# A change to a kernel

A Trainium2 kernel in raw Bass. Each change is traced through the code before it is run; then its result is given, and at the end why.

## The inputs

From the reference program:

~~~python
kernel_name = 'mk_perceiver_d1_seqx_r4_670a15'
~~~

The reference program's inputs, by name, type and shape:

~~~text
x: float32 [4, 256, 256]
ctx_1024: float32 [4, 4096, 256]
L0_xattn_w1_w: float32 [256, 256]
L0_xattn_w1_b: float32 [256]
L0_xattn_w2_w: float32 [256, 512]
L0_xattn_w2_b: float32 [256]
L0_attn_q_w: float32 [256, 256]
L0_attn_q_b: float32 [256]
L0_attn_k_w: float32 [256, 256]
L0_attn_k_b: float32 [256]
L0_attn_v_w: float32 [256, 256]
L0_attn_v_b: float32 [256]
L0_attn_o_w: float32 [256, 256]
L0_attn_o_b: float32 [256]
L0_ffn_gate_w: float32 [8, 256]
L0_ffn_wg: float32 [8, 1024, 256]
L0_ffn_wu: float32 [8, 1024, 256]
L0_ffn_wd: float32 [8, 256, 1024]
~~~

## The kernel

This version passes the check below. Parts that the changes do not touch are left out, as marked.

~~~python
import concourse.bass as bass
from concourse import mybir
from contextlib import ExitStack
F32 = mybir.dt.float32
F32R = mybir.dt.float32r
I32 = mybir.dt.int32
BF16 = mybir.dt.bfloat16
ALU = mybir.AluOpType
ACT = mybir.ActivationFunctionType
X_AXIS = mybir.AxisListType.X
P = 128
BATCH, NTOK, D = 4, 256, 256
KEYS = 4096
TOK = BATCH * NTOK
TILES = TOK // P
TPB = NTOK // P
DUOS = TILES // 2
DC = D // P
KT = KEYS // P
BANK = 512
# ... lines 21 to 23 left out
PAIR = 2
# ... lines 25 to 29 left out
UNITS = [(t, hc) for t in range(2) for hc in range(DC)]
# ... lines 31 to 34 left out
WORK = [(b, u) for b in range(BATCH) for u in range(len(UNITS))]
LOOK = 3
GROUP0 = [GROUPS * n for n in range(len(WORK) + 1)]
E, INNER, TOPK = 8, 1024, 2
IC = INNER // P
MAT = D * INNER // P
SLOT_TILES = (TOK * TOPK + E * (P - 1)) // P
# ... lines 42 to 44 left out
EVEN = SLOT_TILES + SLOT_TILES % 2
PLACES = 4
SPARE = P
PICKS = TOPK * TILES
WARM = 5
WARM_SCORES = 3
KEPT = STRIPS * HEADS * QUAD
FILLS = ["queries", "keys", "values"]
GATE_MEAN, GATE_CENTRED = 1, 3
LAST_ROOT, LAST_NORM, LAST_TURN, LAST_BIAS = 2, 3, 4, 5
LAST_ROWS = [(0, 2), (2, 4), (4, 6), (6, 7), (7, 8)]
ROWS_BANK = [7, 7, 1, 2, 3]
# ... lines 57 to 63 stand in the diff
FIRST_AT, SECOND_AT = [1, 2, 3, 5], [4, 6, 7, 8]
ROOT_FIRST, ROOT_SECOND = [0, 1, 2, 4], [3, 5, 6, 7]
ACT_EVICTS = CHUNKS - 1
NORM_SECOND = 5
RAW, SPLIT, VALS = 6, 3, 6
ON_POOL = [[], [2, 4, 6], [2, 4, 6], [2, 4, 6]]
TURN_FREE = [14, 16, 12]
# ... lines 71 to 77 stand in the diff
AHEAD = 4
# ... lines 79 to 84 stand in the diff
    with stack:
        def sb(name, cols, dt=F32):
            return stack.enter_context(nc.sbuf_tensor(name, [P, cols], dt))
        def sem(name):
            return stack.enter_context(nc.semaphore(name))
        x3_dram = nc.dram_tensor("normed_rows", [TOK + SPARE, D], F32).ap()
        sum_dram = nc.dram_tensor("sums_by_token", [TOK + SPARE, D], F32).ap()
        region_a = sb("region_a", 2 * KT * D)
        region_s = sb("region_s", TPB * KEYS)
        region_w = sb("region_w", RAW * DC * BANK)
# ... lines 95 to 109 left out
        _, pT_f, _, headsT_f = cut(region_s, [TILES * D, 4 * BANK, DC * TOK, DC * TOK])
# ... lines 111 to 115 left out
        x3n_f, place_row_f, place_prob_f, _, xrT_f, place_tile_f, _ = cut(
            region_s, [TILES * D, PICKS * P // 2, PARTS * PICKS * EVEN // 2, PICKS * P // 2 - PARTS * PICKS * EVEN // 2,
                       DC * TOK, PARTS * PICKS * EVEN // 2, DC * TOK - PARTS * PICKS * EVEN // 2])
        x3n = x3n_f.rearrange("p (t d) -> p t d", t=TILES)
        place_row = place_row_f.bitcast(BF16).rearrange("p (i r) -> p i r", i=PICKS)
        xrT = xrT_f.rearrange("p (c n) -> p c n", c=DC)
# ... lines 122 to 126 left out
        xr_t = sb("residual", TILES * D)
        xr = xr_t[:, :].rearrange("p (t d) -> p t d", t=TILES)
# ... lines 129 to 132 left out
        def two_parts(name, cols):
            return [stack.enter_context(nc.sbuf_tensor(f"{name}_{part}", [P, cols], F32R)) for part in ("high", "low")]
# ... lines 135 to 142 left out
        w_hi, w_lo = [t[:, 0:RING * DC * BANK].rearrange("p (r c n) -> p r c n", r=RING, c=DC) for t in wide_parts]
# ... lines 144 to 148 left out
        gate = sb("centred_gate", DC * E)[:, :].rearrange("p (c e) -> p c e", c=DC)
# ... lines 150 to 154 left out
        tile_of_token = sb("tile_of_token", PICKS * PAIR, BF16)[:, :].rearrange("p (i a) -> p i a", a=PAIR)
        each_tile = sb("each_tile", EVEN, BF16)[:, :]
# ... lines 157 to 163 left out
        earlier, ones = sb("earlier", P, BF16), sb("ones", P, BF16)
# ... lines 165 to 167 left out
        bn = sb("ln_stats", TILES * 6)[:, :].rearrange("p (t s) -> p t s", t=TILES)
        mv = sb("ln_mean_var", TILES * 2)[:, :].rearrange("p (t s) -> p t s", t=TILES)
        sd, shift = sb("ln_sd", TILES), sb("ln_shift", TILES)
        rstd = sb("ln_rstd", TILES)
# ... lines 172 to 184 left out
        less_top = sb("logits_below_top", TILES * E)[:, :].rearrange("p (t e) -> p t e", t=TILES)
        level = sb("level_with_top", TILES * E)[:, :].rearrange("p (t e) -> p t e", t=TILES)
        nth = sb("choices", TOPK * BLOCKS * E, BF16)[:, :].rearrange("p (n t e) -> p n t e", n=TOPK, t=BLOCKS)
        top = [sb(f"top{n}", TILES) for n in range(TOPK)]
        winner = [sb(f"winner{n}", TILES) for n in range(TOPK)]
        behind, gsum = sb("behind", TILES), sb("gate_sum", TILES)
        lower_i = sb("lower_i", E * (E + 1))[:, :].rearrange("p (e f) -> p e f", e=E)
        weighed = sb("weighed", E * (E + 1))[:, :].rearrange("p (e f) -> p e f", e=E)
        past_first = sb("past_first", TILES * E)[:, :].rearrange("p (t e) -> p t e", t=TILES)
        started = sb("started", E * E)[:, :].rearrange("p (e f) -> p e f", e=E)
        picked_f = sb("picked", TOPK * TILES * E)[:, :]
        picked = picked_f.rearrange("p (n t e) -> p n t e", n=TOPK, t=TILES)
        late_mask, pairs_f = picked_f, late_rows.rearrange("p t d -> p (t d)")[:, 0:P]
        prob, prob_rest = sb("prob", PICKS), sb("prob_rest", PICKS)
        slot, row_i = sb("slot", PICKS, I32), sb("row_i", PICKS, I32)
        row_of_pick, tile_of_pick = [sb(name, PICKS * PAIR, BF16)[:, :].rearrange("p (i a) -> p i a", a=PAIR) for name in ("row_of_pick", "tile_of_pick")]
        prob_parts = sb("prob_parts", PARTS * PICKS * PAIR, BF16)[:, :].rearrange("p (v i a) -> p v i a", v=PARTS, a=PAIR)
        place_tile = place_tile_f.bitcast(BF16).rearrange("p (i v j) -> p i v j", i=PICKS, v=PARTS)
        place_prob = place_prob_f.bitcast(BF16).rearrange("p (i v j) -> p i v j", i=PICKS, v=PARTS)
        beside = sb("spare_or_none", SLOT_TILES)
        weight = sb("weights", SLOT_TILES)
# ... lines 206 to 211 left out
        psum = stack.enter_context(nc.psum_tensor("psum", [P, 8 * BANK], F32))
        bank = [psum[:, n * BANK:(n + 1) * BANK] for n in range(8)]
# ... lines 214 to 235 left out
        proj_done, proj_out = sem("proj_done"), sem("proj_out")
# ... lines 237 to 243 left out
        heads_ready = sem("heads_ready")
        shifted = [sem(f"shifted{b}") for b in range(BATCH)]
        p2c_done, heads_added, sd3_ready, rstd3_ready = sem("p2c_done"), sem("heads_added"), sem("sd3_ready"), sem("rstd3_ready")
        p3_done, p3_act = sem("p3_done"), sem("p3_act")
        gate_centred, behind_scaled = sem("gate_centred"), sem("behind_scaled")
# ... lines 249 to 251 left out
        probs_placed, weights_found = sem("probs_placed"), sem("weights_found")
# ... lines 253 to 255 left out
        tokens_ready, owner_ready = sem("tokens_ready"), sem("owner_ready")
# ... lines 257 to 259 left out
        xg_turned, xgT_high, xgT_ready = sem("xg_turned"), sem("xgT_high"), sem("xgT_ready")
        high_ready, low_ready = sem("high_ready"), sem("low_ready")
        g_done, u_done = sem("g_done"), sem("u_done")
        silu_ready, hid_ready = sem("silu_ready"), sem("hid_ready")
# ... lines 264 to 284 left out
        def group_of(k):
            j, g = divmod(k, 2 * DC)
            return w_up[j % UPS].rearrange("p (g c n) -> p g c n", g=2 * DC, c=DC)[:, g]
# ... lines 288 to 311 left out
        def _(sp):
# ... lines 313 to 359 left out
            def load_up(j):
                n = j % UPS
                rows = expert_of(up_weights, j)
                if j >= UPS:
                    sp.wait_ge(low_ready, (j - UPS + 1) * 4)
# ... lines 365 to 380 left out
            for b in range(BATCH):
                sp.wait_ge(proj_out, FILL_ORDER.index((b, 2)) + 1)
                sp.dma_start(v_wide[0:WIN, b * STRIPS + 1], v_wide[WIN:P, b * STRIPS]).then_inc(shifted[b], 16)
                sp.dma_start(v_wide[WIN:P, b * STRIPS + 1], v_wide[0:WIN, b * STRIPS + 2]).then_inc(shifted[b], 16)
            sp.wait_ge(local_done, len(WORK))
# ... lines 386 to 390 left out
            begin_sums(0, TILES // 2, 2)
            store_rows(0)
            sp.wait_ge(localpv_done, len(WORK))
# ... lines 394 to 396 left out
            begin_sums(TILES // 2, TILES, len(LAST_ROWS))
# ... lines 398 to 411 left out
        def _(pool):
# ... lines 413 to 429 left out
            nc.gpsimd.iota(tile_of_token.rearrange("p (n t) a -> p n t a", n=TOPK), pattern=[[0, TOPK], [P, TILES], [0, PAIR]], base=0,
# ... lines 431 to 455 left out
            nc.gpsimd.iota(each_tile, pattern=[[P, EVEN]], base=0, channel_multiplier=0,
# ... lines 457 to 488 left out
            def root(rows, at, done):
                two = slice(2 * rows, 2 * rows + 2)
                pool.wait_ge(var_ready, at)
                nc.gpsimd.tensor_tensor(sd[:, two], mv[:, two, 1], eps_c[:, :].broadcast_to([P, 2]), ALU.add).then_inc(sd_ready, 1)
# ... lines 493 to 495 left out
            def root_second(b):
                two = slice(2 * b, 2 * b + 2)
                root(b, SECOND_AT[b], ROOT_SECOND[b])
                nc.gpsimd.tensor_tensor(shift[:, two], mv[:, two, 0], rstd[:, two], ALU.mult).then_inc(shifting, 1)
                pool.wait_ge(shifting, b + 1)
                nc.gpsimd.tensor_tensor(shift[:, two], zeros[:, 0:2], shift[:, two], ALU.subtract).then_inc(bias2_ready, 1)
            def rows_biased(b):
# ... lines 503 to 506 left out
                nc.gpsimd.tensor_tensor(part, part, obr[:, :].rearrange("p (a d) -> p a d", a=1).broadcast_to([P, TPB, D]),
                                        ALU.add).then_inc(biased, 1)
            def add_b2(b):
# ... lines 510 to 512 left out
                nc.gpsimd.tensor_tensor(part, part, b2r[:, :].rearrange("p (a d) -> p a d", a=1).broadcast_to([P, TPB, D]),
                                        ALU.add).then_inc(b2_added, 1)
            highs = PAIRS - len(HIGH_ACT)
            for b in range(BATCH):
# ... lines 517 to 520 left out
                for ch in ON_POOL[b]:
                    pool.wait_ge(ctxT_high, b * CHUNKS + ch + 1)
                    nc.gpsimd.tensor_tensor(ctxT_lo[:, split_of(b, ch)], raw[(b * CHUNKS + ch) % RAW], ctxT_hi[:, split_of(b, ch)].bitcast(F32),
                                            ALU.subtract).then_inc(ctxT_low_pool, 1)
# ... lines 525 to 530 left out
                for g in range(PAIRS):
# ... lines 532 to 537 left out
                    if g % 2 == 0:
                        pool.wait_ge(val_high, b * highs + g + 1 - sum(h < g for h in HIGH_ACT))
                        nc.gpsimd.tensor_tensor(val_lo[:, at], part, val_hi[:, at].bitcast(F32), ALU.subtract).then_inc(val_low_pool, 1)
# ... lines 541 to 548 left out
            def root_last(s):
# ... lines 550 to 552 left out
                nc.gpsimd.tensor_tensor(sd[:, part], mv[:, part, 1], eps_c[:, :].broadcast_to([P, count]), ALU.add).then_inc(sd3_ready, 1)
                pool.wait_ge(sd3_ready, s + 1)
                nc.gpsimd.tensor_tensor(rstd[:, part], sd[:, part], minus_half[:, :].broadcast_to([P, count]), ALU.pow).then_inc(rstd3_ready, 1)
            for n, (b, u) in enumerate(WORK):
                pool.wait_ge(inv_ready, n + 1)
                nc.gpsimd.tensor_tensor(local[u], local[u], over_keys(hinv[:, u, :]), ALU.mult).then_inc(normed, 1)
# ... lines 559 to 562 left out
                if n == GATE_CENTRED:
                    pool.wait_ge(heads_ready, GATE_MEAN + 1)
                    nc.gpsimd.tensor_tensor(gate, gwT, gate_mean[:, :].rearrange("p (a e) -> p a e", a=1).broadcast_to([P, DC, E]),
                                            ALU.subtract).then_inc(gate_centred, 1)
                if n == LAST_BIAS:
                    rows_biased(BATCH - 1)
            pool.indirect_dma_start(out=xg[AHEAD - 1], out_offset=None, in_=up_weights.rearrange("e m p (a n) -> (e m p a) n", n=D),
                                    in_offset=bass.IndirectOffsetOnAxis(ap=spare_i[:, 0:1], axis=0)).then_inc(spare_gathered, 16)
            root_last(2)
            for s in range(3, len(LAST_ROWS)):
                root_last(s)
                pool.wait_ge(rstd3_ready, s + 1)
# ... lines 575 to 582 stand in the diff
                    pool.wait_ge(xgT_ready, j - AHEAD + 1)
                pool.indirect_dma_start(
                    out=xg[n], out_offset=None,
                    in_=x3_dram, in_offset=bass.IndirectOffsetOnAxis(ap=token[:, j:j + 1], axis=0)).then_inc(xg_loaded[n], 16)
            def store_results(j):
                n = j % 2
                pool.wait_ge(y_ready, j + 1)
                if j == 0:
                    pool.wait_ge(sums_begun, 32)
                if j > 0:
                    pool.wait_ge(y_stored[1 - n], 16 * ((j - 1) // 2 + 1))
                    pool.wait_ge(paused, j)
                nc.gpsimd.tensor_tensor(pool_pause[:, 0:1], zeros[:, 0:1], zeros[:, 0:1], ALU.add).then_inc(paused, 1)
                pool.indirect_dma_start(
                    out=sum_dram, out_offset=bass.IndirectOffsetOnAxis(ap=token[:, j:j + 1], axis=0),
                    in_=yt[n], in_offset=None, compute_op=ALU.add).then_inc(y_stored[n], 16)
            pool.wait_ge(rstd3_ready, len(LAST_ROWS))
            pool.wait_ge(behind_ready, 1)
            nc.gpsimd.tensor_tensor(behind[:, :], behind[:, :], rstd[:, :], ALU.mult).then_inc(behind_scaled, 1)
# ... lines 602 to 604 left out
            pool.wait_ge(tokens_ready, 1)
# ... lines 606 to 614 left out
            for n in range(SLOT_TILES - ADDED):
                pool.indirect_dma_start(
                    out=back[n], out_offset=None,
                    in_=sum_dram, in_offset=bass.IndirectOffsetOnAxis(ap=token[:, ADDED + n:ADDED + n + 1], axis=0)).then_inc(rows_back[n], 16)
            def scatter_out(j, rows):
                pool.indirect_dma_start(
                    out=out_rows, out_offset=bass.IndirectOffsetOnAxis(ap=token[:, j:j + 1], axis=0),
# ... lines 622 to 629 left out
        def _(act):
# ... lines 631 to 658 left out
            for i in range(BATCH // 2):
                for n in range(2):
                    b = i * 2 + n
                    def ctx_out(ch):
# ... lines 663 to 666 left out
                        elif b > 0:
# ... lines 668 to 702 left out
                    for g in range(PAIRS):
# ... lines 704 to 711 left out
                        elif g % 2 == 1 and k + 1 < PIECES:
# ... lines 713 to 719 left out
            def project_out(b, f):
                act.wait_ge(proj_done, FILL_ORDER.index((b, f)) + 1)
                cols = slice(b * NTOK, (b + 1) * NTOK)
                for c in range(DC):
# ... lines 724 to 726 left out
                    elif f == 1:
# ... lines 728 to 733 left out
                last.then_inc(proj_out, 1)
            def local_softmax(n):
                b, u = WORK[n]
                act.wait_ge(less_max, n + 1)
                nc.scalar.activation(local[u], local[u], ACT.Exp, scale=float(DH) ** -0.5).then_inc(local_exp, 1)
            def local_evict(n):
                b, u = WORK[n]
# ... lines 741 to 744 left out
            def local_out(n):
                b, u = WORK[n]
# ... lines 747 to 752 left out
                last.then_inc(heads_ready, 1)
            def rows_turned3(s):
                t0, t1 = LAST_ROWS[s]
                act.wait_ge(p3_done, s + 1)
                copy(xrT[:, :, t0 * P:t1 * P], bank[ROWS_BANK[s]][:, 0:DC * (t1 - t0) * P].rearrange("p (c n) -> p c n", c=DC)).then_inc(p3_act, 1)
            def high(k):
                if k >= RING:
                    j, g = divmod(k - RING, 2 * DC)
                    act.wait_ge((g_done, u_done)[g // 2], j * 2 + g % 2 + 1)
                copy(w_hi[:, k % RING], group_of(k)).then_inc(high_ready, 1)
# ... lines 763 to 767 left out
            for n in range(len(WORK)):
                local_evict(n)
                if n > 0:
                    local_out(n - 1)
                if n + LOOK < len(WORK):
                    local_softmax(n + LOOK)
                if n == LAST_TURN:
                    rows_turned(BATCH - 1)
                if n in FILL_AT:
# ... lines 777 to 785 stand in the diff
            act.wait_ge(up_loaded[0], 16)
            high(0)
            high(1)
            def tile_step(j):
                n = j % 2
# ... lines 791 to 796 stand in the diff
                if j + 1 < SLOT_TILES:
                    act.wait_ge(up_loaded[(j + 1) % UPS], 16 * ((j + 1) // UPS + 1))
                    high(4 * j + 4)
                if j > 0:
                    tile_hidT(j - 1, 1 - n)
                if j + 1 < SLOT_TILES:
                    high(4 * j + 5)
                    high(4 * j + 6)
            def tile_hidT(j, n):
# ... lines 806 to 816 left out
        def _(dve):
            step = [0]
            def then(ins):
                step[0] += 1
                ins.then_inc(dve_step, 1)
                dve.wait_ge(dve_step, step[0])
            def statistics(two):
                for t in two:
                    last = nc.vector.bn_stats(bn[:, t, :], xr[:, t, :])
                then(last)
# ... lines 827 to 829 left out
            def normalise(s, rows=None):
                two = slice(2 * s, 2 * s + 2)
                if s == 0:
                    dve.wait_ge(sd_ready, FIRST_AT[s])
                    then(nc.vector.reciprocal(rstd[:, two], sd[:, two]))
                else:
                    dve.wait_ge(rstd_ready, ROOT_FIRST[s])
                for t in rows or range(2 * s, 2 * s + 2):
                    nc.vector.tensor_scalar(xn[s][:, t - 2 * s, :], xr[:, t, :], mv[:, t, 0:1], rstd[:, t:t + 1],
                                            ALU.subtract, ALU.mult).then_inc(xn_ready, 1)
# ... lines 840 to 842 left out
            def key_sides():
                dve.wait_ge(third_loaded, 16)
                then(nc.vector.tensor_reduce(side[:, :], head_rows[:, :].rearrange("p (j a) -> p a j", a=SIDES), axis=X_AXIS, op=ALU.add))
                for a in range(SIDES):
                    for c in range(DC):
                        nc.vector.tensor_tensor(kb_side[a][:, c:c + 1], kbc[:, c:c + 1], side[:, a:a + 1], ALU.mult).then_inc(sides_ready, 1)
                dve.wait_ge(sides_ready, SIDES * DC)
            def first_queries():
                dve.wait_ge(proj_done, 1)
                for c in range(DC):
                    last = nc.vector.tensor_scalar(qT[:, c, 0:NTOK], bank[2][:, c * NTOK:(c + 1) * NTOK], qbc[:, c:c + 1], None, ALU.add)
                last.then_inc(proj_out, 1)
            def first_keys():
                dve.wait_ge(proj_done, 2)
                for a in range(SIDES):
                    for c in range(DC):
                        last = nc.vector.tensor_scalar(k_side[:, a, c, 0:NTOK], bank[3][:, c * NTOK:(c + 1) * NTOK], kbc[:, c:c + 1], side[:, a:a + 1],
                                                       ALU.add, ALU.mult)
                last.then_inc(proj_out, 1)
            def first_values():
# ... lines 863 to 866 left out
                last.then_inc(proj_out, 1)
            def local_max(n):
                b, u = WORK[n]
                dve.wait_ge(local_done, n + 1)
                nc.vector.tensor_reduce(hmax[:, u, :], seen_scores(), axis=X_AXIS, op=ALU.max).then_inc(row_max, 1)
# ... lines 872 to 874 left out
                nc.vector.tensor_tensor(by_quad(local[u]), seen_scores(), by_quad(over_keys(hmax[:, u, :])),
                                        ALU.subtract).then_inc(less_max, 1)
            def local_sum(n):
                b, u = WORK[n]
                dve.wait_ge(local_exp, n + 1)
                nc.vector.tensor_reduce(hsum[:, u, :], local[u], axis=X_AXIS, op=ALU.add).then_inc(row_sum, 1)
                dve.wait_ge(row_sum, n + 1)
                nc.vector.reciprocal(hinv[:, u, :], hsum[:, u, :]).then_inc(inv_ready, 1)
            for i in range(BATCH // 2):
                for n in range(2):
                    b = i * 2 + n
                    def ctx_low(b, ch):
                        at = b * CHUNKS + ch
                        dve.wait_ge(ctxT_high, at + 1)
                        nc.vector.tensor_tensor(ctxT_lo[:, at % SPLIT], raw[at % RAW], ctxT_hi[:, at % SPLIT].bitcast(F32),
                                                ALU.subtract).then_inc(ctxT_low_dve, 1)
                    def value_low(g):
                        if g in HIGH_ACT:
                            dve.wait_ge(val_high_act, b * len(HIGH_ACT) + HIGH_ACT.index(g) + 1)
# ... lines 894 to 896 left out
                        nc.vector.tensor_tensor(val_lo[:, at], ctx_sb[n][:, g * PAIR:(g + 1) * PAIR, :], val_hi[:, at].bitcast(F32),
                                                ALU.subtract).then_inc(val_low_dve, 1)
                    def outputs(b):
                        dve.wait_ge(fused_done, b + 1)
                        dve.wait_ge(b2_added, b + 1)
                        for t in range(TPB):
                            part = xr[:, b * TPB + t, :]
                            last = nc.vector.scalar_tensor_tensor(out=part, in0=bank[6 + t][:, 0:D], scalar=linv[:, t:t + 1], in1=part,
                                                                  op0=ALU.mult, op1=ALU.add)
                        last.then_inc(rest_added, 1)
                        dve.wait_ge(rest_added, b + 1)
                        for t in range(TPB):
                            part = xr[:, b * TPB + t, :]
                            last = nc.vector.tensor_tensor(part, part, bank[6 + t][:, D:2 * D], ALU.add)
# ... lines 911 to 914 left out
                    def queries_low(b):
                        for kc in range(DC):
                            dve.wait_ge(queries_high, b * DC + kc + 1)
                            last = nc.vector.scalar_tensor_tensor(out=bf_lo[:, b % 2, kc], in0=bank[2 + kc][:, 0:NTOK],
                                                                  scalar=b1c[:, kc:kc + 1], in1=bf_hi[:, b % 2, kc].bitcast(F32),
                                                                  op0=ALU.add, op1=ALU.subtract)
# ... lines 921 to 926 left out
                    for ch in range(CHUNKS):
# ... lines 928 to 930 left out
                        if b == 0 and ch < ACT_EVICTS:
                            dve.wait_ge(scores_out, (ch + 1) * TPB + FIRST)
                            both = region_s[:, :].rearrange("p (t k) -> p t k", t=TPB)[:, :, ch * BANK:(ch + 1) * BANK]
                            then(nc.vector.tensor_reduce(cmax[:, :, ch], both, axis=X_AXIS, op=ALU.max))
                        for t in range(TPB if b > 0 or ch >= ACT_EVICTS else 0):
                            dve.wait_ge(scores_done, b * (CHUNKS * TPB) + (ch * TPB + t + 1) + FIRST)
                            nc.vector.tensor_scalar(scores[t][:, ch * BANK:(ch + 1) * BANK], score_bank(ch, t), float(D) ** -0.5, LOWEST, ALU.mult, ALU.max,
                                                    accum_out=cmax[:, t, ch:ch + 1]).then_inc(scores_out, 1)
                            if ch == CHUNKS - 1:
                                dve.wait_ge(scores_out, b * (CHUNKS * TPB) + ch * TPB + t + 1 + FIRST)
                                nc.vector.tensor_reduce(nmax[:, t:t + 1], cmax[:, t, :], axis=X_AXIS, op=ALU.max, negate=True).then_inc(max_ready, 1)
# ... lines 942 to 949 left out
                    def probs_low(g):
                        dve.wait_ge(probsT_high, b * PAIRS + g + 1)
                        nc.vector.tensor_tensor(pT_lo[:, g % 2], probs_bank(g).rearrange("p (k n) -> p k n", k=PAIR), pT_hi[:, g % 2].bitcast(F32),
                                                ALU.subtract).then_inc(probsT_ready, 1)
                    for g in range(PAIRS):
# ... lines 955 to 962 left out
                        if b < 2 and g in LATE_NORM:
                            at = (b + 2) * TPB + LATE_NORM.index(g)
# ... lines 965 to 976 left out
                    then(nc.vector.tensor_reduce(lsum[:, :], lpart, axis=X_AXIS, op=ALU.add))
                    then(nc.vector.reciprocal(linv[:, :], lsum[:, :]))
# ... lines 979 to 985 left out
            def output(s):
# ... lines 987 to 990 left out
                nc.vector.tensor_tensor(part, part, bank[ROWS_BANK[s]][:, 0:(t1 - t0) * D].rearrange("p (t d) -> p t d", t=t1 - t0),
                                        ALU.add).then_inc(heads_added, 1)
                dve.wait_ge(heads_added, s + 1)
                statistics(range(t0, t1))
            def normalise_rows(s):
                dve.wait_ge(rstd3_ready, s + 1)
                for t in range(*LAST_ROWS[s]):
                    nc.vector.tensor_scalar(x3n[:, t, :], xr[:, t, :], mv[:, t, 0:1], rstd[:, t:t + 1],
                                            ALU.subtract, ALU.mult).then_inc(x3_ready[s], 1)
# ... lines 1000 to 1002 left out
            for n in range(len(WORK)):
                if n + 1 < len(WORK):
# ... lines 1005 to 1007 left out
                if n + LOOK < len(WORK):
                    local_max(n + LOOK)
                if n == 0:
                    statistics(range(TILES - TPB, TILES))
            def low(k):
                dve.wait_ge(high_ready, k + 1)
                nc.vector.tensor_tensor(w_lo[:, k % RING], group_of(k), w_hi[:, k % RING].bitcast(F32), ALU.subtract).then_inc(low_ready, 1)
            output(2)
            normalise_rows(0)
            normalise_rows(1)
            output(3)
# ... lines 1019 to 1025 stand in the diff
            for n in range(TOPK):
                left = (seen, less_top)[n]
                then(nc.vector.tensor_reduce(top[n][:, :], left, axis=X_AXIS, op=ALU.max))
                then(nc.vector.tensor_tensor(level, left, over_e(top[n]), ALU.is_equal))
                then(nc.vector.tensor_tensor(level, level, ranked, ALU.mult))
                then(nc.vector.tensor_reduce(winner[n][:, :], level, axis=X_AXIS, op=ALU.max))
                nc.vector.tensor_tensor(nth[:, n, 0:TILES, :], ranked, over_e(winner[n]), ALU.is_equal).then_inc(picks_ready, 1)
                dve.wait_ge(picks_ready, n + 1)
                if n == 0:
                    then(nc.vector.scalar_tensor_tensor(out=less_top, in0=nth[:, 0, 0:TILES, :], scalar=LOWEST, in1=seen, op0=ALU.mult, op1=ALU.add))
            nc.vector.tensor_tensor(behind[:, :], top[1][:, :], top[0][:, :], ALU.subtract).then_inc(behind_ready, 1)
            dve.wait_ge(ranks_done, 1)
            counts = bank[5][:, TILES * E:BLOCKS * E]
            ranks = bank[5][:, 0:TILES * E].rearrange("p (t e) -> p t e", t=TILES)
            def over_t(cols):
                return cols.rearrange("p (a e) -> p a e", a=1).broadcast_to([P, TILES, E])
            then(nc.vector.tensor_tensor(started, counts.rearrange("p (e a) -> p e a", a=1).broadcast_to([P, E, E]),
                                         steps[:, :].rearrange("p (a k) -> p a k", a=1).broadcast_to([P, E, E]), ALU.is_gt))
            nc.vector.tensor_tensor(level, ranks, over_t(first_slot[:, :]), ALU.add)
            then(nc.vector.tensor_reduce(need[:, 0:E], started, axis=X_AXIS, op=ALU.add))
            then(nc.vector.tensor_tensor(weighed, need[:, :].rearrange("p (a f) -> p a f", a=1).broadcast_to([P, E, E + 1]), lower_i, ALU.mult))
            then(nc.vector.tensor_reduce(more_at[:, :], weighed, axis=X_AXIS, op=ALU.add))
            then(nc.vector.scalar_tensor_tensor(out=past_first, in0=ranks, scalar=float(P), in1=over_t(more_at[:, :]), op0=ALU.is_ge, op1=ALU.mult))
            then(nc.vector.tensor_tensor(level, level, past_first, ALU.add))
            for n in range(TOPK):
                last = nc.vector.tensor_tensor(picked[:, n], level, nth[:, n, 0:TILES, :], ALU.mult)
            then(last)
            with nc.allow_low_precision(reason="one whole number below 4096 and zeros"):
                then(nc.vector.tensor_reduce(slot[:, :], picked.rearrange("p n t e -> p (n t) e"), axis=X_AXIS, op=ALU.add))
            then(nc.vector.tensor_scalar(row_i[:, :], slot[:, :], P - 1, None, ALU.bitwise_and))
            def twice(cols):
                return cols.rearrange("p (i a) -> p i a", a=1).broadcast_to([P, PICKS, PAIR])
            nc.vector.tensor_tensor(tile_of_pick, twice(slot[:, :]), twice(row_i[:, :]), ALU.subtract)
            then(nc.vector.tensor_copy(row_of_pick, twice(row_i[:, :])))
            def pairs(cols, n):
                return cols.rearrange("p i (h a) -> p i h a", a=PAIR) if len(cols.shape) == 3 else cols.rearrange(
                    "p (i h a) -> p i h a", i=1, a=PAIR).broadcast_to([P, n, cols.shape[1] // PAIR, PAIR])
            def per_pick(cols, n):
                return cols.rearrange("p i (h a) -> p i h a", h=1).broadcast_to([P, cols.shape[1], n // PAIR, PAIR])
            is_tile = pairs(place_tile[:, :, 0], PICKS)
            then(nc.vector.tensor_tensor(is_tile, pairs(each_tile, PICKS), per_pick(tile_of_pick, EVEN), ALU.is_equal))
            nc.vector.tensor_scalar(place_tile[:, :, 1], place_tile[:, :, 0], row_number[:, :], None, ALU.mult)
            nc.vector.tensor_tensor(pairs(place_tile[:, :, 2], PICKS), is_tile, per_pick(tile_of_token, EVEN), ALU.mult).then_inc(tiles_placed, 1)
            for n in range(PLACES):
                part = slice(n * PICKS // PLACES, (n + 1) * PICKS // PLACES)
                nc.vector.tensor_tensor(pairs(place_row[:, part], PICKS), pairs(row_numbers, PICKS // PLACES), per_pick(row_of_pick[:, part], P),
                                        ALU.is_equal).then_inc(places_ready, 1)
            dve.wait_ge(gate_exp, 1)
            then(nc.vector.tensor_scalar(gsum[:, :], behind[:, :], 1.0, None, ALU.add))
            then(nc.vector.reciprocal(prob[:, 0:TILES], gsum[:, :]))
            then(nc.vector.tensor_tensor(prob[:, TILES:PICKS], behind[:, :], prob[:, 0:TILES], ALU.mult))
            dve.wait_ge(inverse_done, 1)
# ... lines 1078 to 1091 stand in the diff
                dve.wait_ge(xg_turned, j + 1)
                nc.vector.tensor_copy(xgT_hi[:, n], bank[7][:, 0:DC * P]).then_inc(xgT_high, 1)
                dve.wait_ge(xgT_high, j + 1)
                nc.vector.tensor_tensor(xgT_lo[:, n], bank[7][:, 0:DC * P], xgT_hi[:, n].bitcast(F32), ALU.subtract).then_inc(xgT_ready, 1)
            def tile_hid(j, n, half):
                dve.wait_ge(silu_ready, j * 2 + half + 1)
                dve.wait_ge(u_done, j * 2 + half + 1)
                cols = slice(half * BANK, (half + 1) * BANK)
                return nc.vector.tensor_tensor(hid[n][:, cols], silu[n][:, cols], bank[2 + half], ALU.mult)
            def tile_y(j, n):
                dve.wait_ge(y_done, j + 1)
                if j == 0:
                    dve.wait_ge(tokens_ready, 2)
                if j > 1:
                    dve.wait_ge(y_stored[n], 16 * (j // 2))
                if j < SLOT_TILES - 1:
                    nc.vector.tensor_scalar(yt[n], bank[6][:, 0:D], weight[:, j:j + 1], None, ALU.mult).then_inc(y_ready, 1)
                else:
                    dve.wait_ge(shared_added, 1)
# ... lines 1111 to 1122 stand in the diff
                elif j + 1 < SLOT_TILES:
                    low(4 * j + 4)
                    tile_xgT(j + 1, 1 - n)
                tile_hid(j, n, 0)
                if j + 1 < SLOT_TILES:
                    low(4 * j + 5)
# ... lines 1129 to 1134 stand in the diff
                if j == SLOT_TILES - 1:
                    dve.wait_ge(tokens_turned, 1)
                    nc.vector.tensor_scalar(same, bank[7][:, 0:P], before_last[:, :], None, ALU.is_equal).then_inc(same_found, 1)
                if j > 0:
                    tile_y(j - 1, 1 - n)
                if j == 1:
                    then(nc.vector.tensor_tensor(begun, more_start, more_at[:, 1:E].rearrange("p (a e) -> p a e", a=1).broadcast_to([P, MORE, E - 1]),
                                                 ALU.is_ge))
                    with nc.allow_low_precision(reason="a count up to 7"):
                        nc.vector.tensor_reduce(owner[:, :], begun, axis=X_AXIS, op=ALU.add).then_inc(owner_ready, 1)
            dve.wait_ge(y_ready, ADDED + 1)
            dve.wait_ge(rows_back[0], 16)
            nc.vector.tensor_tensor(back[0], yt[ADDED % 2], back[0], ALU.add).then_inc(rows_added, 1)
            dve.wait_ge(rows_back[1], 16)
            dve.wait_ge(shared_done, 1)
            nc.vector.tensor_tensor(back[1], back[1], bank[7][:, 0:D], ALU.add).then_inc(shared_added, 1)
            tile_y(SLOT_TILES - 1, 0)
        @block.tensor
        def _(pe):
# ... lines 1154 to 1195 left out
            def local_score(n):
                b, u = WORK[n]
# ... lines 1198 to 1220 left out
            for i in range(BATCH // 2):
                for n in range(2):
# ... lines 1223 to 1294 left out
                    for g in range(PAIRS):
# ... lines 1296 to 1299 left out
                        if b == BATCH - 1 and g == 4:
                            pe.wait_ge(proj_out, 1)
                            project(0, 2, bank[2])
                    if b + 1 == BATCH:
                        pe.wait_ge(masks_ready, 1 + TPB)
                        pe.wait_ge(proj_out, len(FILLS))
# ... lines 1306 to 1309 left out
            def local_turn(n, g):
                b, u = WORK[n]
# ... lines 1312 to 1317 left out
            def local_weigh(n):
                b, u = WORK[n]
                t, hc = UNITS[u]
                if n > 0:
                    pe.wait_ge(heads_ready, n)
                else:
                    pe.wait_ge(x1_ready, BATCH + FIRST)
                if t == 0:
                    pe.wait_ge(proj_out, FILL_ORDER.index((b, 2)) + 1)
                else:
                    pe.wait_ge(shifted[b], 32)
                if n == GATE_MEAN:
                    for c in range(DC):
                        nc.tensor.matmul(mean_sum, even_share[:, :], gwT[:, c, :], start=c == 0, stop=c == DC - 1)
                for strip, lo, hi in ([(0, 0, P)] if t == 0 else [(1, 0, WIN), (2, WIN, P)]):
                    for g in range(GROUPS):
                        at = GROUP0[n] + g
                        pe.wait_ge(localT_ready, at + 1)
                        for k, h in blocks(u, g):
                            last = nc.tensor.matmul(bank[6][k * QUAD:(k + 1) * QUAD, lo:hi], v_wide[:, b * STRIPS + strip, hc * HPC + h, :],
                                                    pT[:, at % 4, k, lo:hi], start=g == 0, stop=g == GROUPS - 1)
                last.then_inc(localpv_done, 1)
            def project_next(b, f):
                pe.wait_ge(x2T_ready, b + 1)
                if (b, f) != (1, 0):
                    pe.wait_ge(proj_out, FILL_ORDER.index((b, f)))
# ... lines 1344 to 1346 left out
                    pe.wait_ge(heads_added, 2)
                project(b, f, bank[7])
            local_score(1)
            pe.wait_ge(x1_ready, BATCH + FIRST)
            project_next(1, 0)
            local_score(2)
            project_next(1, 1)
            def output_rows(s):
                pe.wait_ge(heads_ready, ROWS_HEADS[s])
# ... lines 1356 to 1362 stand in the diff
                for t in range(t0, t1):
                    for c in range(DC):
                        last = nc.tensor.matmul(bank[ROWS_BANK[s]][:, (t - t0) * D:(t - t0 + 1) * D], headsT[:, c, t * P:(t + 1) * P],
                                                owT[:, c, :], start=c == 0, stop=c == DC - 1)
                last.then_inc(p2c_done, 1)
            def rows_turn3(s):
# ... lines 1369 to 1377 stand in the diff
                last.then_inc(p3_done, 1)
            def logits(s):
# ... lines 1380 to 1386 stand in the diff
                if n + LOOK < len(WORK):
                    if WORK[n + LOOK][1] == 0:
                        pe.wait_ge(proj_out, FILL_ORDER.index((WORK[n + LOOK][0], 1)) + 1)
                    local_score(n + LOOK)
# ... lines 1391 to 1400 stand in the diff
                if n in FILL_AT:
                    project_next(*FILL_AT[n])
                if n in ROWS_AT:
                    output_rows(ROWS_AT[n])
# ... lines 1405 to 1418 stand in the diff
            logits(4).then_inc(p3_done, 1)
            def keep_warm(times):
                for _ in range(times):
                    nc.tensor.matmul(bank[7][:, 0:D], zeros[:, 0:P], zeros[:, 0:D], start=True, stop=True)
            for n in range(TOPK):
                keep_warm(WARM_ROUTED[n])
                pe.wait_ge(picks_ready, n + 1)
                ranks = bank[5][:, 0:BLOCKS * E].rearrange("p (t e) -> p t e", t=BLOCKS)
                nc.tensor.matmul(ranks, earlier[:, :], nth[:, n], start=n == 0, stop=False)
                for t in range(TILES):
                    last = nc.tensor.matmul(ranks[:, t + 1:], ones[:, :], nth[:, n, t:t + 1, :].broadcast_to([P, TILES - t, E]),
                                            start=False, stop=n == TOPK - 1 and t == TILES - 1)
            last.then_inc(ranks_done, 1)
            keep_warm(WARM_ROUTED[2])
            pe.wait_ge(tiles_placed, 1)
            for i in range(PICKS):
                pe.wait_ge(places_ready, i * PLACES // PICKS + 1)
                nc.tensor.matmul(bank[6][:, 0:2 * EVEN], place_row[:, i, :], place_tile[:, i, 0:2].rearrange("p v j -> p (v j)"),
                                 start=i == 0, stop=False)
# ... lines 1438 to 1448 stand in the diff
                if j > 0:
                    pe.wait_ge(xgT_ready, j)
                for c in range(DC):
                    last = turn(bank[7][:, c * P:(c + 1) * P], xg[n][:, c * P:(c + 1) * P])
                last.then_inc(xg_turned, 1)
            def turn_hid(j, n):
                pe.wait_ge(hid_ready, j + 1)
                if j > 0:
                    pe.wait_ge(hidT_ready, j * 2)
# ... lines 1458 to 1462 left out
            def tile_up(j, n):
                for g in range(2 * DC):
                    pe.wait_ge(low_ready, j * 4 + g + 1)
# ... lines 1466 to 1469 left out
                    elif g == 2 and j > 0:
                        pe.wait_ge(hid_ready, j)
                    for c in range(DC):
                        cols = slice(c * P, (c + 1) * P)
                        parts = ((xgT_hi, w_lo), (xgT_hi, w_hi), (xgT_lo, w_hi))
                        for m, (rows, w) in enumerate(parts):
                            if g == 0 and c == 0 and m == 2:
                                pe.wait_ge(xgT_ready, j + 1)
                            last = nc.tensor.matmul(bank[g], rows[:, n, cols], w[:, (4 * j + g) % RING, c, :],
                                                    start=c == 0 and m == 0, stop=c == DC - 1 and m == len(parts) - 1)
                    last.then_inc((g_done, u_done)[g // 2], 1)
# ... lines 1481 to 1492 left out
                    rows = w_down[n][:, ic * D:(ic + 1) * D]
                    last = nc.tensor.matmul(to[:, 0:D], hidT[n][:, ic * P:(ic + 1) * P], rows,
                                            start=ic == 0, stop=ic == IC - 1)
                    if ic == IC - 1:
                        last.then_inc(y_done, 1)
            keep_warm(WARM_ROUTED[4])
            tile_turn(0)
            for _ in range(WARM_ROUTED[5]):
                nc.tensor.matmul(bank[5][:, 0:D], zeros[:, 0:P], zeros[:, 0:D], start=True, stop=True)
# ... lines 1502 to 1507 stand in the diff
            pe.wait_ge(tokens_wide, 1)
            turn(bank[7][:, 0:P], last_tokens).then_inc(tokens_turned, 1)
            tile_down(SLOT_TILES - 2, 1, range(TPG))
            turn_hid(SLOT_TILES - 1, 0)
            tile_down(SLOT_TILES - 2, 1, range(TPG, IC))
            pe.wait_ge(silu_ready, 2 * SLOT_TILES)
            tile_down(SLOT_TILES - 1, 0, range(TPG), bank[0])
            pe.wait_ge(same_found, 1)
            pe.wait_ge(y_ready, ADDED + 1)
# ... lines 1517 to 1552 left out
~~~

## The check

Each version is built for the chip and then run in the instruction-level simulator with its race detector on. The run must end, and the outputs must be finite and agree with the reference within bounds. A version can fail by a data race, a semaphore race, a deadlock, NaN or inf, wrong values, a read of memory that it has not written, or a refusal by the build. The simulator fills memory that was never written with NaN and refuses most reads of bytes that still belong to an earlier tile.

## Change 1, to the kernel above

~~~diff
--- before.py
+++ after.py
@@ -57,7 +57,7 @@
 ROWS_HEADS = [len(UNITS), 2 * len(UNITS), 3 * len(UNITS), len(WORK) - 2, len(WORK)]
 BLOCKS = TILES + 1
 WARM_ROUTED = [1, 1, 6, 4, 2, 1]
-RING = 3
+RING = 4
 UPS = 3
 SETUP_AT, SETUP_BANK = CHUNKS - 3, [6, 7, 3, 3]
 LATE_STATS, LATE_ROOT, LATE_NORM, LATE_TURN, LATE_COPY = 4, 10, [9, 11], 12, 14
@@ -71,7 +71,8 @@
 PARTS = 3
 FILL_AT = {0: (2, 0), 1: (2, 1), 3: (1, 2), 6: (3, 0), 7: (3, 1), 8: (2, 2), 11: (3, 2)}
 ROWS_AT = {5: 0, 10: 1}
-TURNS_AT = {12: 0, 13: 1}
+TURNS_AT = {9: 0, 12: 1}
+LOGITS_AT = {11: 0, 14: 1}
 ROOTS_AT = {8: 0, 13: 1}
 FILL_ORDER = [(0, 0), (0, 1), (0, 2), (1, 0), (1, 1)] + list(FILL_AT.values())
 HIGH_ACT = [5, 9, 13]
@@ -79,6 +80,7 @@
 EPS = 1e-5
 LOWEST = -3.0e38
 MASKED = -1.0e30
+LOGITS0 = 2 * P
 FIRST = 1
 def perceiver(nc, x, ctx, ctx_cols, first_weights, w2_b, second_weights, third_weights, o_b, up_weights, down_weights, out):
     stack = ExitStack()
@@ -575,8 +577,6 @@
                 for t in range(*LAST_ROWS[s]):
                     nc.gpsimd.tensor_scalar(x3n[:, t, :], xr[:, t, :], mv[:, t, 0:1], rstd[:, t:t + 1],
                                             ALU.subtract, ALU.mult).then_inc(x3_ready[s], 1)
-            pool.wait_ge(high_ready, 1)
-            nc.gpsimd.tensor_tensor(w_lo[:, 0], group_of(0), w_hi[:, 0].bitcast(F32), ALU.subtract).then_inc(low_ready, 1)
             def gather_rows(j):
                 n = j % AHEAD
                 if j >= AHEAD:
@@ -777,9 +777,10 @@
                     project_out(*FILL_AT[n])
                 if n in TURNS_AT:
                     rows_turned3(TURNS_AT[n])
+                if n == len(WORK) - 2:
+                    rows_turned3(2)
                 if n == LAST_NORM:
                     rows_normed(BATCH - 1)
-            rows_turned3(2)
             local_out(len(WORK) - 1)
             for s in range(3, len(LAST_ROWS)):
                 rows_turned3(s)
@@ -791,6 +792,7 @@
                 high(4 * j + 3)
                 if j > 0:
                     act.wait_ge(hid_ready, j)
+                act.wait_ge(g_done, j * 2 + 1)
                 nc.scalar.activation(silu[n][:, 0:BANK], bank[0], ACT.Silu).then_inc(silu_ready, 1)
                 act.wait_ge(g_done, j * 2 + 2)
                 nc.scalar.activation(silu[n][:, BANK:INNER], bank[1], ACT.Silu).then_inc(silu_ready, 1)
@@ -1019,7 +1021,7 @@
             normalise_rows(2)
             output(4)
             dve.wait_ge(p3_done, len(LAST_ROWS) + 1)
-            seen = bank[0][:, 0:TILES * E].rearrange("p (t e) -> p t e", t=TILES)
+            seen = bank[6][:, LOGITS0:LOGITS0 + TILES * E].rearrange("p (t e) -> p t e", t=TILES)
             def over_e(col):
                 return col[:, :].rearrange("p (t a) -> p t a", a=1).broadcast_to([P, TILES, E])
             ranked = priority[:, :].rearrange("p (a e) -> p a e", a=1).broadcast_to([P, TILES, E])
@@ -1078,14 +1080,7 @@
             found = bank[6][:, 0:2 * EVEN].rearrange("p (v j) -> p v j", v=2)[:, :, 0:SLOT_TILES]
             then(nc.vector.tensor_scalar(beside[:, :], found[:, 0], minus_spare[:, :], spare_row[:, :], ALU.mult, ALU.add))
             nc.vector.tensor_tensor(token[:, :], beside[:, :], found[:, 1], ALU.add).then_inc(tokens_ready, 1)
-            then(nc.vector.tensor_copy(prob_parts[:, 0], twice(prob[:, :])))
-            then(nc.vector.tensor_tensor(prob_rest[:, :], prob[:, :], prob_parts[:, 0, :, 0], ALU.subtract))
-            then(nc.vector.tensor_copy(prob_parts[:, 1], twice(prob_rest[:, :])))
-            then(nc.vector.tensor_tensor(prob_parts[:, 2], twice(prob_rest[:, :]), prob_parts[:, 1], ALU.subtract))
-            for v in range(PARTS):
-                last = nc.vector.tensor_tensor(pairs(place_prob[:, :, v], PICKS), is_tile, per_pick(prob_parts[:, v], EVEN), ALU.mult)
-            last.then_inc(probs_placed, 1)
-            dve.wait_ge(low_ready, 1)
+            low(0)
             low(1)
             low(2)
             def tile_xgT(j, n):
@@ -1111,12 +1106,18 @@
                     nc.vector.scalar_tensor_tensor(out=yt[n], in0=bank[0][:, 0:D], scalar=weight[:, j:j + 1], in1=back[1],
                                                    op0=ALU.mult, op1=ALU.add).then_inc(y_ready, 1)
             tile_xgT(0, 0)
-            dve.wait_ge(weights_found, 1)
-            nc.vector.tensor_reduce(weight[:, :], bank[6][:, 0:PARTS * EVEN].rearrange("p (v j) -> p j v", v=PARTS)[:, 0:SLOT_TILES],
-                                    axis=X_AXIS, op=ALU.add).then_inc(tokens_ready, 1)
+            low(3)
+            then(nc.vector.tensor_copy(prob_parts[:, 0], twice(prob[:, :])))
+            then(nc.vector.tensor_tensor(prob_rest[:, :], prob[:, :], prob_parts[:, 0, :, 0], ALU.subtract))
+            then(nc.vector.tensor_copy(prob_parts[:, 1], twice(prob_rest[:, :])))
+            then(nc.vector.tensor_tensor(prob_parts[:, 2], twice(prob_rest[:, :]), prob_parts[:, 1], ALU.subtract))
+            for v in range(PARTS):
+                last = nc.vector.tensor_tensor(pairs(place_prob[:, :, v], PICKS), is_tile, per_pick(prob_parts[:, v], EVEN), ALU.mult)
+            last.then_inc(probs_placed, 1)
             for j in range(SLOT_TILES):
                 n = j % 2
-                low(4 * j + 3)
+                if j > 0:
+                    low(4 * j + 3)
                 if j == 0:
                     tile_xgT(1, 1)
                     low(4)
@@ -1129,6 +1130,10 @@
                 tile_hid(j, n, 1).then_inc(hid_ready, 1)
                 if j + 1 < SLOT_TILES:
                     low(4 * j + 6)
+                if j == 0:
+                    dve.wait_ge(weights_found, 1)
+                    nc.vector.tensor_reduce(weight[:, :], bank[6][:, 0:PARTS * EVEN].rearrange("p (v j) -> p j v", v=PARTS)[:, 0:SLOT_TILES],
+                                            axis=X_AXIS, op=ALU.add).then_inc(tokens_ready, 1)
                 if j == 2:
                     nc.vector.tensor_copy(before_last[:, :], token[:, ADDED:ADDED + 1])
                     nc.vector.tensor_copy(last_tokens, token[:, ADDED + 1:ADDED + 2].broadcast_to([P, P])).then_inc(tokens_wide, 1)
@@ -1356,7 +1361,7 @@
                 if s == 0:
                     pe.wait_ge(x2T_ready, BATCH)
                 elif s == 1:
-                    pe.wait_ge(proj_out, FILL_ORDER.index((2, 2)) + 1)
+                    pe.wait_ge(p3_act, 1)
                 else:
                     pe.wait_ge(less_max, len(WORK))
                 t0, t1 = LAST_ROWS[s]
@@ -1369,9 +1374,9 @@
                 t0, t1 = LAST_ROWS[s]
                 pe.wait_ge(heads_added, s + 1)
                 if s == 0:
+                    pe.wait_ge(proj_out, FILL_ORDER.index((2, 2)) + 1)
+                elif s == 1:
                     pe.wait_ge(proj_out, len(FILL_ORDER))
-                if s == 1:
-                    pe.wait_ge(p3_act, 1)
                 for c in range(DC):
                     for t in range(t0, t1):
                         last = turn(bank[ROWS_BANK[s]][:, (c * (t1 - t0) + t - t0) * P:(c * (t1 - t0) + t - t0 + 1) * P], xr[:, t, c * P:(c + 1) * P])
@@ -1380,7 +1385,7 @@
                 pe.wait_ge(p3_act, s + 1)
                 for t in range(*LAST_ROWS[s]):
                     for c in range(DC):
-                        last = nc.tensor.matmul(bank[0][:, t * E:(t + 1) * E], xrT[:, c, t * P:(t + 1) * P], gate[:, c, :],
+                        last = nc.tensor.matmul(bank[6][:, LOGITS0 + t * E:LOGITS0 + (t + 1) * E], xrT[:, c, t * P:(t + 1) * P], gate[:, c, :],
                                                 start=c == 0, stop=c == DC - 1)
                 return last
             for n in range(len(WORK)):
@@ -1391,10 +1396,14 @@
                 pe.wait_ge(normed, n + 1)
                 local_turn(n, 0)
                 local_turn(n, 1)
+                if n > 0:
+                    if n in LOGITS_AT:
+                        pe.wait_ge(heads_ready, n - 1)
+                        pe.wait_ge(gate_centred, 1)
+                        logits(LOGITS_AT[n])
+                    local_weigh(n - 1)
                 if n == len(WORK) - LOOK:
                     output_rows(2)
-                if n > 0:
-                    local_weigh(n - 1)
                 if n == LAST_TURN:
                     pe.wait_ge(proj_out, FILL_ORDER.index((BATCH - 1, 0)))
                     rows_turn(BATCH - 1)
@@ -1405,14 +1414,12 @@
                 if n in TURNS_AT:
                     rows_turn3(TURNS_AT[n])
                 if n == len(WORK) - 2:
+                    rows_turn3(2)
                     output_rows(3)
-                    pe.wait_ge(gate_centred, 1)
-                    logits(0)
-            rows_turn3(2)
-            logits(1)
+            pe.wait_ge(heads_ready, len(WORK) - 1)
+            logits(2)
             local_weigh(len(WORK) - 1)
             rows_turn3(3)
-            logits(2)
             output_rows(4)
             logits(3)
             rows_turn3(4)
@@ -1438,11 +1445,12 @@
                 last = nc.tensor.matmul(bank[6][:, EVEN:2 * EVEN], place_row[:, i, :], place_tile[:, i, 2], start=False, stop=i == PICKS - 1)
             last.then_inc(inverse_done, 1)
             keep_warm(WARM_ROUTED[3])
-            pe.wait_ge(probs_placed, 1)
-            for i in range(PICKS):
-                last = nc.tensor.matmul(bank[6][:, 0:PARTS * EVEN], place_row[:, i, :], place_prob[:, i].rearrange("p v j -> p (v j)"),
-                                        start=i == 0, stop=i == PICKS - 1)
-            last.then_inc(weights_found, 1)
+            def place_weights():
+                pe.wait_ge(probs_placed, 1)
+                for i in range(PICKS):
+                    last = nc.tensor.matmul(bank[6][:, 0:PARTS * EVEN], place_row[:, i, :], place_prob[:, i].rearrange("p v j -> p (v j)"),
+                                            start=i == 0, stop=i == PICKS - 1)
+                last.then_inc(weights_found, 1)
             def tile_turn(j):
                 n = j % AHEAD
                 pe.wait_ge(xg_loaded[n], 16 * (j // AHEAD + 1))
@@ -1502,6 +1510,10 @@
             for j in range(SLOT_TILES):
                 n = j % 2
                 tile_up(j, n)
+                if j == 0:
+                    place_weights()
+                if j == 1:
+                    pe.wait_ge(tokens_ready, 2)
                 if 0 < j < SLOT_TILES - 1:
                     tile_down(j - 1, 1 - n)
             pe.wait_ge(xgT_ready, SLOT_TILES)
~~~

### Trace

1. The hunks in order:
- `RING` 3→4: slots of `w_hi`, `w_lo`.
- `TURNS_AT` {9:0, 12:1}, new `LOGITS_AT` {11:0, 14:1}: moves rows_turn3 / rows_turned3 / logits.
- `LOGITS0 = 256`: logits go to bank 6, columns 256..319, instead of bank 0.
- Pool loses its wait on `high_ready` and the split of group 0 (`w_lo[:, 0]`, `low_ready`).
- act: `rows_turned3(2)` moves into n=14. `tile_step` gains a wait on `g_done`.
- DVE: `seen` in bank 6; `low(0)` added; `prob_parts`, `place_prob` and `probs_placed` move behind `tile_xgT(0,0)` and `low(3)`; the weight reduce moves into j=0.
- PE: waits of output_rows(1), rows_turn3(0) and rows_turn3(1) change; logits are moved; `place_weights()` runs after `tile_up(0)`; a `tokens_ready` 2 wait at j=1.

2. RING=4, size. A slot is DC*BANK = 2*512 = 1024 fp32, so `t[:, 0:RING*DC*BANK]` needs 4096 columns in `wide_parts`. Its declaration is in the left-out lines 135-142, so neither the width nor what else lies at 3072..4095 can be checked here. The slice suggests a tensor wider than the ring. This stays open, without a printed contradiction.

3. RING=4, order. act: `high(0)`, `high(1)`; high(2) must stand in left-out lines; tile_step(0) runs `high(3)`, k=3<4, no wait. `high(4)`: divmod(0,4) waits g_done 1; `high(5)` g_done 2; `high(6)` u_done 1; tile_step(1) `high(7)` u_done 2. Each frees precisely the slot it rewrites. `low(k)` waits `high_ready` k+1, and that increment came after PE had finished group k-4, so `w_lo[k%4]` is free as well.

Is a hidden wait lost? With RING=3, `high(3)` waited g_done 1, and that covered the read of bank 0 by silu. The new `act.wait_ge(g_done, j * 2 + 1)` replaces it for every j.

4. `low_ready` counts. DVE now issues low(0),1,2, then 3, then 4,5,6 at j=0, then `low(4*j+3)` for j>0: 7, 8.., up to 91 at j=22. Each k occurs once, in order, from one engine. `load_up` waits (j-2)*4, and each low follows its high, so both readers of `w_up` are done. The removed Pool block carried only the `high_ready` wait and that one increment; DVE's `low(0)` carries both.

5. Can the tile start deadlock? DVE `low(3)` needs high_ready 4, which act reaches without PE. PE `tile_up(0)` g=3 needs low_ready 4, which comes before DVE waits on xg_turned 2. Then DVE writes probs_placed. PE runs `place_weights()` after tile_up(0), needing only probs_placed. DVE j=0 goes through tile_hid 0 and 1 (silu_ready, u_done), low(4..6) (act's highs need g_done 2 and u_done 1), then weights_found. PE tile_up(1) g=0..2 needs low_ready 5..7, given before that wait; g=3 needs 8, after it, and `place_weights` is already earlier in PE's order. No cycle. The calls of tile_turn(1) and turn_hid(0, 0) are in left-out lines, and either place before or after place_weights fits.

6. Bank 6 at the weights. EVEN=24, so columns 0..71 are written with start at i=0. The prior read `found` comes before DVE's probs_placed. DVE's reduce waits weights_found. The next writer is tile_down(0) at j=1, and `pe.wait_ge(tokens_ready, 2)` stands before it. tile_y(0) runs at DVE j=1, after the reduce in j=0.

7. Logits share bank 6 with local_weigh. Does a later start destroy them? From the first logits on, local_weigh writes columns lo:hi ≤128. The Trainium skill's PSUM page says a first matmul clears written bits over the bank and quadrants, not data. Each logits group (c=0,1) is finished before local_weigh starts, and each local_weigh group is finished before logits, all in PE order. So columns 256..319 keep their sums. DVE reads them after p3_done 6.

8. PE write against act's read of bank 6 (a collision by bank and quadrant). logits(0) at n=11 waits heads_ready 10, so local_out(9) has read; local_weigh(10) comes after. logits(1) at n=14 waits 13. logits(2) waits 15, covering local_out(14). logits(3) has no wait on heads_ready of its own: does it overlap local_out(15)? `output_rows(4)` just before it waits `ROWS_HEADS[4]` = 16. Closed. The placing matmuls that rewrite columns 0..47 wait `tiles_placed`, after all reads of `seen`.

9. Bank 7 in the local phase. FILL_ORDER has 12 entries, (2,2) at index 10. n=8: project (2,2). n=9: rows_turn3(0) waits proj_out 11 and heads_added 1. act's rows_turned3(0) at n=9 gives p3_act 1. n=10: output_rows(1) waits p3_act 1. n=11: project (3,2), where a wait on heads_added 2 is visible in project_next, its condition left out. n=12: rows_turn3(1) waits heads_added 2 and proj_out 12, whose last increment is act's at n=11. Every handover is closed, taking that condition to be (3,2).

10. Waits at n=9 and n=14. act n=9 does local_evict(9), local_out(8) (PE weigh(8) at n=9), softmax(12) (PE score(12) at n=9), then p3_done 1; PE reaches it. At n=14 PE rows_turn3(2) waits heads_added 3, from `output(2)` after DVE's loop. That loop's last printed needs are local_done 16 (PE score(15) at n=12) and local_exp 16 (act n=12). p2c_done 3 comes from output_rows(2) at PE n=13: heads_ready 12 at act n=12, less_max 16. Then output_rows(3) needs heads_ready 14, from act's local_out(13), before act's rows_turned3(2). act n=15 then follows PE n=15. After the loop heads_ready 15 comes from act n=15. No cycle.

11. xrT written from n=9. Its offset is 2048+1024+576+448 = 4096, width 2048; pT is 2048..4095, headsT 6144..8191. Does an earlier occupant of 4096..6143 still live? The name is left out. If it were x2T in the same layout, rows 0 and 1 cover batches 0 and 1, last projected at n=3; rows 2 at n=14 follow (3,2). act's p3_done wait orders those PE reads.

12. gate_centred comes at Pool n=3, before logits(0). p3_act 1, 2, 3 precede logits 0, 1, 2 (act n=9, 12, 14). p3_done still reaches 6.

13. Weighing: the riskiest new access is logits in bank 6 between local_weigh calls, closed by `pe.wait_ge(heads_ready, n - 1)`, the wait on len(WORK)-1 and output_rows(4). The fourth ring slot's space stays unseen, as does whether silu or hid shares bytes with place_row. The printed lines show no fault; a pass is forecast.

Verdict before the run: it passes the check (chance of passing: 80 in 100).

### Result

The version passed the check. It also gave the right result on a Trainium2 chip.

## Why change 1 passed

A near version failed with a data race:

~~~text
PsumBankConflict: PSUM bank conflict (core 0): PE WRITE(psum) and the earlier Activation READ(psum) both use PSUM bank 0, partitions 0-31, and nothing orders them: the earlier instruction is Activation instruction #314 and engine PE is only synchronized with Activation instructions through #311.
Prior Instruction I-2041 : ACT Activation out=[dt.float32@region_w_set+3584:[[6144, 128], [1, 512]]] in=[dt.float32@psum_set:[[4096, 128], [1, 512]], 0, 1, 0] func=ActivationFunctionType.Silu  update:S[silu_ready]++1
[cut]
~~~

From that version to this one:

~~~diff
--- before.py
+++ after.py
@@ -793,4 +793,5 @@
                 if j > 0:
                     act.wait_ge(hid_ready, j)
+                act.wait_ge(g_done, j * 2 + 1)
                 nc.scalar.activation(silu[n][:, 0:BANK], bank[0], ACT.Silu).then_inc(silu_ready, 1)
                 act.wait_ge(g_done, j * 2 + 2)
~~~

The easiest break is `ACT.Silu` reading `bank[0]` in `tile_step(j)`. With `RING = 3`, `high(4*j+3)` computed `divmod(4*j, 4)` and so waited for `g_done` to reach 2j+1. That wait was there for the ring slot, but it also held the Silu until PE had finished group 0 of tile j. With `RING = 4`, `high(3)` has no wait at all, and for j>0 `high(4*j+3)` waits only for `u_done` to reach 2j, which belongs to the previous tile. `act.wait_ge(g_done, j * 2 + 1)` states the lost order again.

The near version differs in that line alone. Its message names a Silu that updates `silu_ready`, reads PSUM bank 0 and ran before PE's write; PE is synchronized with Activation only through #311, and the Silu is #314. Nothing held the Silu for the matmuls whose result it should read. The message does not print the tile; likely it is tile 0.

The deciding rule comes from the code and the message: the reader needs a wait on the producer's completion, and the slot wait that gave it moved. The Trainium skill's PSUM page adds that two engines on one bank and quadrant at once raise an error on the chip and mostly give wrong reads. The near version on the chip: not run.

The trace in hindsight. The forecast was right. Step 3 decided it: it recounted the slot waits for four slots, saw that the old wait for `g_done` 1 "covered the read of bank 0 by silu", and named the line that replaces it for every j. Step 13 calls the logits in bank 6 the riskiest access; the pass covers those waits but no run shown leaves one out, while the near version leaves out the one in step 3. Step 2 (width of `wide_parts`), step 3 (place of `high(2)`), step 8 (bank read by `local_out`), step 9 (condition on `heads_added`) and step 11 (x2T) rest on left-out lines or a guess. The pass shows that the fourth slot fits. The message puts this `silu` output in `region_w`, whereas `place_row` lies in `region_s`; for `hid` nothing is printed.

To carry over. When a ring of buffers gets deeper, recompute which semaphore value each slot wait now asks for, and check every later instruction on that engine that relied on the old value, such as a PSUM read of the same matmul group.
